# A change to a kernel

A Trainium2 kernel in raw Bass. Each change is traced through the code before it is run; then its result is given, and at the end why.

## The inputs

The reference program's inputs, by name, type and shape:

~~~text
L0_attn_x: float32 [32, 512, 256]
L0_attn_Wq: float32 [256, 256]
L0_attn_bq: float32 [256]
L0_attn_Wk: float32 [256, 256]
L0_attn_bk: float32 [256]
L0_attn_Wv: float32 [256, 256]
L0_attn_bv: float32 [256]
L0_attn_Wo: float32 [256, 256]
L0_attn_bo: float32 [256]
L0_ffn_ln_gamma: float32 [256]
L0_ffn_ln_beta: float32 [256]
L0_ffn_fc1_q: int32 [256, 1024]
L0_ffn_fc1_scales: float32 [2, 1024]
L0_ffn_fc1_bias: float32 [1024]
L0_ffn_fc2_q: int32 [1024, 256]
L0_ffn_fc2_scales: float32 [8, 256]
L0_ffn_fc2_bias: float32 [256]
~~~

## The kernel

This version passes the check below. Parts that the changes do not touch are left out, as marked.

~~~python
from contextlib import ExitStack
import concourse.bass as bass
from concourse import mybir
import numpy as np
F32 = mybir.dt.float32
F32R = mybir.dt.float32r
I32 = mybir.dt.int32
ALU = mybir.AluOpType
ACT = mybir.ActivationFunctionType
P = 128
EPS = 1e-5
class Event:
    def __init__(self, sem, per, step=1, early=0):
        self.sem, self.per, self.step, self.early = sem, per, step, early
    def done(self, instruction):
        return instruction.then_inc(self.sem, self.step)
    def value(self, batch, k):
        return (batch + self.early) * (self.per * self.step) + (k + 1) * self.step
class Waiter:
    def __init__(self, engine, i):
        self.engine, self.i, self.known = engine, i, {}
    def alone(self, event, shift=0, k=None):
        self.need(event, shift, k)
        self.engine.sem_inc(self.idle, 1)
    def need(self, event, shift=0, k=None):
        k = event.per - 1 if k is None else k
        if self.known.get((id(event), shift), -1) >= k:
            return
        self.known[(id(event), shift)] = k
        value = event.value(self.i + shift, k)
        if not isinstance(value, int) or value > 0:
            self.engine.wait_ge(event.sem, value)
def build(nc, x, wq_t, bq, wk_t, bk, wv_t, bv, wo_t, bo, gamma, beta, q1, sc1, b1, q2, sc2, b2, out):
    B, S, D = x.shape
    F = q1.shape[1]
    HEADS = 16
    HD = D // HEADS
    C = S // P
    T = D // P
    HT = HEADS // T
    FT = F // P
    HALF = P // 2
    U = C * T
    HV = HT // 2
    G1, G2 = sc1.shape[0], sc2.shape[0]
    SLOTS = 4
# ... lines 47 to 49 left out
    with ExitStack() as ctx:
        def sb(name, shape, dtype=F32):
            return ctx.enter_context(nc.sbuf_tensor(name, shape, dtype))
        def bank(name):
            return ctx.enter_context(nc.psum_tensor(name, [P, 512], F32))
        def sem(name):
            return ctx.enter_context(nc.semaphore(name))
        w_hi = {n: sb(f"w{n}_hi", [P, T, D], F32R) for n in "qkvo"}
        w_lo = {n: sb(f"w{n}_lo", [P, T, D], F32R) for n in "qkvo"}
        w1_q = sb("w1_q", [P, T, F], F32R)
# ... lines 60 to 65 left out
        ones = sb("ones", [P, 1])
        table_warm = sb("table_warm", [P, 1])
# ... lines 68 to 71 left out
        scale_1 = sb("scale_1", [P, T, FT])
        bias_1 = sb("bias_1", [P, FT])
        beta_w1 = sb("beta_w1", [P, T, FT])
        bias_1in = sb("bias_1in", [P, FT])
        gamma_c, beta_c, bv_c = sb("gamma_c", [P, T]), sb("beta_c", [P, T]), sb("bv_c", [P, T])
        bias_o = sb("bias_o", [P, D])
# ... lines 78 to 83 left out
        phi_q, phi_k = sb("phi_q", [P, T, S]), sb("phi_k", [P, T, S])
        qk = sb("qk", [P, T, S])
        qh_hi, qh_lo = sb("qh_hi", [P, T, HV, S], F32R), sb("qh_lo", [P, T, HV, S], F32R)
        k_hi, k_lo = sb("k_hi", [P, T, S], F32R), sb("k_lo", [P, T, S], F32R)
# ... lines 88 to 103 left out
        def staged(ap, shape=None):
            ap = ap.rearrange("p a n -> p (a n)")
            return ap if shape is None else ap.rearrange("p (g n) -> p g n", n=shape[-1])
        w1_i = [staged(probs[t][:, :, :]) for t in range(T)]
        w2_i = [v_pad[:, 2 * n:2 * n + 2, :, :, :].rearrange("p c r a x -> p (c r a x)").rearrange("p (g n) -> p g n", n=D)
                for n in range(2)]
        sc2_b = [staged(silu_f[:, 2 * n:2 * n + 2, :], half_w2) for n in range(2)]
        w2_f = [hn2, res]
        num = [bank(f"num{t}") for t in range(T)]
        state_acc = bank("state_acc")
        sc = [bank(f"sc{r}") for r in range(2)]
        ring = [bank(f"ring{n}") for n in range(3)]
        USES = ["ht0", "v1", "ht1", "f1a", "f1b", "den0", "f2a", "f2b", "den1", "f3a", "f3b", "f4a", "f4b",
                "f5a", "f5b", "f6a", "f6b", "f7a", "f7b", "xt0", "xt1", "z0", "z1", "wo0", "wo1"]
        BORROWED = {"v0": state_acc, "kt0": sc[0], "kt1": sc[1], "f0a": num[0], "f0b": num[1]}
        FFN_USES = {"ht0", "ht1", "z0", "z1"} | {f"f{j}{ab}" for j in range(FT) for ab in "ab"}
        def qk_bank(is_q, m):
            return (sc, num)[m][is_q]
        def ring_bank(use):
            return BORROWED[use] if use in BORROWED else ring[USES.index(use) % 3]
        def ev(name, per, **more):
            return Event(sem(name), per, **more)
        load = ev("load", 1, step=16)
        ln1_st = ev("ln1_st", 1)
# ... lines 128 to 132 left out
        xt_pe, xt_h, xt_l = ev("xt_pe", T), ev("xt_h", T), ev("xt_l", T)
        qk_pe, qk_exp, qk_clip, phi = ev("qk_pe", 2 * T), ev("qk_exp", 2 * T), ev("qk_clip", 2 * T), ev("phi", 2 * T)
# ... lines 135 to 137 left out
        e_kh, e_kl, e_qh, e_ql = ev("e_kh", T), ev("e_kl", T), ev("e_qh", T), ev("e_ql", T)
        sc_pe, masked = ev("sc_pe", U), ev("masked", 2 * U)
        upd_pe, snap = ev("upd_pe", C - 1), ev("snap", C - 1)
        av_pe = ev("av_pe", U)
# ... lines 142 to 147 left out
        F_ = dict(early=1)
# ... lines 149 to 151 left out
        f_a, f_b = ev("f_a", FT, **F_), ev("f_b", FT, **F_)
        silu, sh, sl = ev("silu", FT, **F_), ev("sh", FT, **F_), ev("sl", FT, **F_)
        z_pe, e_out = ev("z_pe", C // 2, **F_), ev("e_out", C // 2, **F_)
        store = ev("store", 2, step=16, **F_)
        Waiter.idle = sem("idle")
        p_const, p_dma = sem("p_const"), sem("p_dma")
        p_wdma = {n: sem(f"p_wdma_{n}") for n in ("k", "q", "v", "o", "1", "2")}
        p_split_a, p_split_v, p_v, p_pe = sem("p_split_a"), sem("p_split_v"), sem("p_v"), sem("p_pe")
        LAST_READ = {
            "v1": (v_sb, 3), "ht0": (ht_l, 0), "ht1": (ht_l, 1), "den0": (den_sb, 0),
            "den1": (den_sb, 1), "z0": (e_out, 0), "z1": (e_out, 1), "wo0": (e_x1, 0), "wo1": (e_x1, 1),
            "xt0": (xt_l, 0), "xt1": (xt_l, 1),
        } | {f"f{j}{ab}": ((f_a, f_b)["ab".index(ab)], j) for j in range(FT) for ab in "ab"}
        def batch_shift(use):
            return -1 if use in FFN_USES else 1 if use in ("xt0", "xt1") else 0
        def free_bank(w, use, present):
            if use == "v0":
                w.need(snap, -1)
                return
            if use in ("kt0", "kt1"):
                w.need(phi, 0, int(use[-1]))
                return
            if use in ("f0a", "f0b"):
                w.need(*((phi, 0, 3) if "v1" in present else (attn, -1)))
                return
            n = USES.index(use)
            m = n - 1
            while True:
                earlier = m < 0
                other = USES[m % len(USES)]
                shift = batch_shift(other) - earlier
                exists = other in present or (earlier and not (isinstance(w.i, int) and w.i + shift >= B))
                if USES.index(other) % 3 == USES.index(use) % 3 and exists:
                    event, k = LAST_READ[other]
                    w.need(event, shift, k)
                    return
                m -= 1
        def pe_split3(e, target, pairs):
            n = 0
            for (lh, ll), (rh, rl) in pairs:
                for a, b in ((lh, rh), (lh, rl), (ll, rh)):
                    last = e.matmul(target, a, b, start=(n == 0), stop=(n == 3 * len(pairs) - 1))
                    n += 1
            return last
        def pe_projection(e, w, n, m, s):
            if m:
                w.need(attn, s - 1)
            else:
                w.need(masked, s - 1)
            cols = slice(m * P, (m + 1) * P)
            last = pe_split3(e, qk_bank("kq".index(n), m)[:, :], [
                ((w_hi[n][:, t, cols], w_lo[n][:, t, cols]), (xt_hi[:, t, :], xt_lo[:, t, :])) for t in range(T)])
            qk_pe.done(last)
        def pe_tokens(e, w, n, lhs, use, present, event):
            free_bank(w, use, present)
            for h in range(2):
                toks = slice((2 * int(use[-1]) + h) * P, (2 * int(use[-1]) + h + 1) * P)
                last = pe_split3(e, ring_bank(use)[:, h * D:(h + 1) * D], [
                    ((lhs[0][:, t, toks], lhs[1][:, t, toks]), (w_hi[n][:, t, :], w_lo[n][:, t, :])) for t in range(T)])
            event.done(last)
        def pe_transposes(e, w, src, t, use, present, event):
            free_bank(w, use, present)
            for c in range(C):
                last = e.transpose(ring_bank(use)[:, c * P:(c + 1) * P], src[:, c, t * P:(t + 1) * P], ident[:, :])
            event.done(last)
        def pe_iteration(e, i, A, Fn, N):
            w = Waiter(e, i)
            present = {u for u in USES if (Fn if u in FFN_USES else N if u in ("xt0", "xt1") else A)}
            def x_transposes():
                w.need(xhat, 1)
                for t in range(T):
                    pe_transposes(e, w, x_hat, t, f"xt{t}", present, xt_pe)
            def ffn_in():
                w.need(e_hn2, -1)
                for t in range(T):
                    pe_transposes(e, w, hn2, t, f"ht{t}", present, ht_pe)
            def fc1(j):
                if not Fn:
                    return
                w.need(ht_l, -1)
                cols = slice(j * P, (j + 1) * P)
                for t in range(T):
                    use = f"f{j}{'ab'[t]}"
                    free_bank(w, use, present)
                    e.matmul(ring_bank(use)[:, :], w1_q[:, t, cols], gt_hi[:, t, :], start=True, stop=False)
                    f_pe.done(e.matmul(ring_bank(use)[:, :], w1_q[:, t, cols], gt_lo[:, t, :], start=False, stop=True))
            def fc2(c):
                if not Fn:
                    return
                w.need(sh, -1)
                w.need(sl, -1)
                n, h = divmod(c, 2)
                if h == 0:
                    free_bank(w, f"z{n}", present)
                toks = slice(c * P, (c + 1) * P)
                last = pe_split3(e, ring_bank(f"z{n}")[:, h * D:(h + 1) * D], [
                    ((s_hi[:, j, toks], s_lo[:, j, toks]), (w2_hi[:, j, :], w2_lo[:, j, :])) for j in range(FT)])
                if h:
                    z_pe.done(last)
            def k_transposes(n):
                w.need(phi, 0, 2)
                free_bank(w, f"kt{n}", present)
                for h in range(2):
                    for t in range(T):
                        c = 2 * n + h
                        last = e.transpose(ring_bank(f"kt{n}")[:, (h * T + t) * P:(h * T + t + 1) * P],
                                           phi_k[:, t, c * P:(c + 1) * P], ident[:, :])
                kt_pe.done(last)
            def scores(u):
                c, t = divmod(u, T)
                w.need(e_kl, 0, t)
                w.need(*((masked, 0, 2 * u - 1) if u else (kt_sb, 0)))
                toks = slice(c * P, (c + 1) * P)
                for n, (ks, qs) in enumerate(((k_hi, qh_hi), (k_lo, qh_hi), (k_hi, qh_lo))):
                    if n == 0:
                        w.need(e_qh, 0, t)
                    if n == 2:
                        w.need(e_ql, 0, t)
                    for r in range(2):
                        half = slice(r * HALF, (r + 1) * HALF)
                        last = e.matmul(sc[r][:, :], ks[half, t, toks], qs[half, t, :, toks],
                                        start=(n == 0), stop=(n == 2))
                sc_pe.done(last)
            def from_state(u):
                c, t = divmod(u, T)
                if c:
                    w.need(snap, 0, c - 1)
                    e.matmul(num[t][:, c * P:(c + 1) * P], state[:, (c - 1) % 2, t, :], phi_q[:, t, c * P:(c + 1) * P],
                             start=False, stop=False, skip_group_check=True)
            def update_state(c):
                w.need(kt_sb, 0, c // 2)
                w.need(v_sb, 0, max(c, 1))
                if c:
                    w.need(snap, 0, c - 1)
                for t in range(T):
                    last = e.matmul(state_acc[:, t * P:(t + 1) * P], k_tok[:, c, t * P:(t + 1) * P],
                                    v_pad[:, c, t * HT // 2:(t + 1) * HT // 2, 0:4:3, :],
                                    start=(c == 0 and t == 0), stop=True, skip_group_check=True)
                upd_pe.done(last)
            def values(u):
                c, t = divmod(u, T)
                w.need(masked, 0, 2 * u + 1)
                w.need(v_sb, 0, c)
                if c == 0:
                    w.need(phi, 0)
                    if Fn:
                        w.need(f_b, -1, 0)
                for odd in range(2):
                    for pair in range(HT // 2):
                        last = e.matmul(
                            num[t][32 * pair:32 * pair + 32, c * P:(c + 1) * P],
                            v_pad[:, c, t * HT // 2 + pair, 2 * odd:2 * odd + 2, :],
                            probs[u % 2][:, 2 * pair + odd, :],
                            start=(c == 0 and odd == 0), stop=(odd == 1), skip_group_check=True)
                av_pe.done(last)
            def denominator(t):
                w.need(qkcum, 0, t)
                free_bank(w, f"den{t}", present)
                den_pe.done(e.matmul(ring_bank(f"den{t}")[:, :], head_ones[:, :], qk[:, t, :], start=True, stop=True))
            def project_v(n):
                if A:
                    w.need(xt_l)
                    pe_tokens(e, w, "v", (xt_hi, xt_lo), f"v{n}", present, v_pe)
            project_v(0)
            if Fn:
                ffn_in()
            project_v(1)
# ... lines 319 to 321 left out
            fc1(0)
            fc1(1)
            if A:
                update_state(0)
                scores(0)
                denominator(0)
            fc1(2)
            if A:
                scores(1)
                values(0)
                denominator(1)
            fc1(3)
            for u in range(2, U):
                if u < 6:
                    fc1(u + 2)
                elif u == 6 and N:
                    x_transposes()
                elif u == 7:
                    fc2(0)
                if A:
                    if u % T == 0 and u // T < C - 1:
                        update_state(u // T)
                    scores(u)
                    from_state(u - 1)
                    values(u - 1)
            fc2(1)
            if A:
                from_state(U - 1)
                values(U - 1)
            def project_kq(m):
                if N:
                    w.need(xt_l, 1)
                    pe_projection(e, w, "k", m, 1)
                    pe_projection(e, w, "q", m, 1)
            project_kq(0)
            if A:
                w.need(at_l)
                for n in range(2):
                    pe_tokens(e, w, "o", (gt_hi, gt_lo), f"wo{n}", present, wo_pe)
            project_kq(1)
            fc2(2)
            fc2(3)
        def ve_norm_x(e, w, s):
            w.need(load, s)
            for c in range(C):
                last = e.bn_stats(stats1[:, c, :], x_in[:, c, :])
            ln1_st.done(last)
            w.alone(ln1_st, s)
            for c in range(C):
                last = e.bn_aggr(mv1[:, c, :], stats1[:, c, :])
            ln1_mv.done(last)
            w.need(ln1_mv, s)
            ln1_ve.done(e.tensor_scalar(ve1[:, :], mv1[:, :, 1], EPS, None, ALU.add))
        def ve_x_hat(e, w, s):
            w.need(ln1_r, s)
            w.need(xt_pe, s - 1)
            for c in range(C):
                last = e.tensor_scalar(x_hat[:, c, :], x_in[:, c, :], mv1[:, c, 0:1], rstd1[:, c:c + 1],
                                       ALU.subtract, ALU.mult)
            xhat.done(last)
        def ve_lo(e, w, bank_, hi, lo, t, hi_event, shift, event):
            w.need(hi_event, shift, t)
            event.done(e.tensor_tensor(lo[:, t, :], bank_, hi[:, t, :].bitcast(F32), ALU.subtract))
        def ve_iteration(e, i, A, Fn, N):
            w = Waiter(e, i)
            def features(n, s):
                m, is_q = n // 2, n % 2
                w.need(qk_exp, s, n)
                w.need(av_pe, s - 1)
                dst = phi_q if is_q else phi_k
                phi.done(e.scalar_tensor_tensor(
                    out=dst[:, m, :], in0=qk_bank(is_q, m)[:, :], scalar=bias_qk1[:, 1 - is_q, m:m + 1],
                    in1=clip[:, n % 2, :], op0=ALU.add, op1=ALU.max))
            def features_(n):
                if N:
                    features(n, 1)
            def cumulate(t, s):
                w.need(phi, s, 2 * t)
                w.need(attn, s - 1)
                kcum.done(e.tensor_tensor_scan(qk[:, t, :], ones[:, 0:1].to_broadcast([P, S]), phi_k[:, t, :], 0.0,
                                               ALU.mult, ALU.add))
            def split_lo(t, s):
                w.need(sc_pe, s - 1)
                w.need(e_kh, s, t)
                e_kl.done(e.tensor_tensor(k_lo[:, t, :], phi_k[:, t, :], k_hi[:, t, :].bitcast(F32), ALU.subtract))
                w.need(e_qh, s, t)
                for v in range(HV):
                    last = e.scalar_tensor_tensor(
                        out=qh_lo[:, t, v, :], in0=phi_q[:, t, :], scalar=head_col[:, v:v + 1],
                        in1=qh_hi[:, t, v, :].bitcast(F32), op0=ALU.mult, op1=ALU.subtract)
                e_ql.done(last)
            def ffn_sum(j):
                if not Fn:
                    return
                w.need(f_a, -1, j)
                w.need(f_pe, -1, T * j + 1)
                slot = silu_f[:, j % SLOTS, :]
                f_b.done(e.scalar_tensor_tensor(out=slot, in0=ring_bank(f"f{j}b")[:, :], scalar=scale_1[:, 1, j:j + 1],
                                                in1=slot, op0=ALU.mult, op1=ALU.add))
            def mask(u):
                w.need(sc_pe, 0, u)
                if u >= 2:
                    w.need(av_pe, 0, u - 2)
                else:
                    w.need(av_pe, -1)
                for r in range(2):
                    masked.done(e.tensor_tensor(
                        probs[u % 2][:, r * HV:(r + 1) * HV, :], sc[r][:, :].rearrange("p (h q) -> p h q", h=HV),
                        causal[:, None, :].to_broadcast([P, HV, P]), ALU.mult))
            def snapshot(c):
                w.need(upd_pe, 0, c)
                if c >= 2:
                    w.need(av_pe, 0, T * c - 1)
                else:
                    w.need(av_pe, -1)
                snap.done(e.tensor_tensor(state[:, c % 2, :, :], state_acc[:, 0:T * P].rearrange("p (t f) -> p t f", t=T),
                                          head_ones[:, None, :].to_broadcast([P, T, P]), ALU.mult))
            def reciprocals(t, n):
                w.need(den_sb, 0, t)
                part = qk[:, t, n * P:(n + 1) * P]
                rden.done(e.reciprocal(part, part))
            def final(n):
                w.need(z_pe, -1, n)
                w.need(e_res, -1)
                cs = slice(2 * n, 2 * n + 2)
                e_out.done(e.scalar_tensor_tensor(
                    out=res[:, cs, :], in0=ring_bank(f"z{n}")[:, :].rearrange("p (c d) -> p c d", c=2), scalar=0.5,
                    in1=res[:, cs, :], op0=ALU.mult, op1=ALU.add))
            if Fn:
                for t in range(T):
                    w.need(ht_h, -1, t)
                    ht_l.done(e.scalar_tensor_tensor(
                        out=gt_lo[:, t, :], in0=ring_bank(f"ht{t}")[:, :], scalar=gamma_c[:, t:t + 1],
                        in1=gt_hi[:, t, :].bitcast(F32), op0=ALU.mult, op1=ALU.subtract))
            if A:
                split_lo(1, 0)
            ffn_sum(0)
            ffn_sum(1)
            if A:
                snapshot(0)
                mask(0)
            ffn_sum(2)
            if Fn:
                w.need(store, -2)
                for c in range(C):
                    last = e.tensor_scalar(res[:, c, :], x1[:, c, :], mv2[:, c, 0:1], tiny[:, 1, c:c + 1],
                                           ALU.subtract, ALU.mult)
                e_hn.done(last)
            if A:
                mask(1)
                reciprocals(0, 0)
            if N:
                ve_norm_x(e, w, 1)
            ffn_sum(3)
            for u in range(2, U):
                if A:
                    if u == U - 1:
                        reciprocals(T - 1, C - 1)
                if N and u == U - 1:
                    for t in range(T):
                        ve_lo(e, w, ring_bank(f"xt{t}")[:, :], xt_hi, xt_lo, t, xt_h, 1, xt_l)
                if A:
                    mask(u)
                    if u % T == 1 and u // T < C - 1:
                        snapshot(u // T)
                    reciprocals(*divmod(u - 1, C))
                if u < 6:
                    ffn_sum(u + 2)
                if N and u == 3:
                    ve_x_hat(e, w, 1)
            def attention(t):
                w.need(rden)
                w.need(av_pe, 0, U - T + t)
                attn.done(e.tensor_tensor(qk[:, t, :], num[t][:, :], qk[:, t, :], ALU.mult))
            if A:
                attention(0)
                ve_lo(e, w, qk[:, 0, :], gt_hi, gt_lo, 0, at_h, 0, at_l)
                attention(1)
                ve_lo(e, w, qk[:, 1, :], gt_hi, gt_lo, 1, at_h, 0, at_l)
            features_(0)
            if Fn:
                final(0)
            features_(1)
            if A:
                w.need(e_xb)
                w.need(e_res, -1)
                for n in range(2):
                    w.need(wo_pe, 0, n)
                    cs = slice(2 * n, 2 * n + 2)
                    e_x1.done(e.tensor_tensor(x1[:, cs, :], ring_bank(f"wo{n}")[:, :].rearrange("p (c d) -> p c d", c=2),
                                              xb[:, cs, :], ALU.add))
                w.need(e_x1)
                for c in range(C):
                    last = e.bn_stats(stats2[:, c, :], x1[:, c, :])
                ln2_v.done(last)
                w.alone(ln2_v, 0, 0)
                for c in range(C):
                    last = e.bn_aggr(mv2[:, c, :], stats2[:, c, :])
                ln2_v.done(last)
                w.need(ln2_v, 0, 1)
                ln2_v.done(e.tensor_scalar(tiny[:, 0, :], mv2[:, :, 1], EPS, None, ALU.add))
                w.need(ln2_p, 0, 0)
                ln2_v.done(e.tensor_tensor(tiny[:, 2, :], tiny[:, 1, :], tiny[:, 1, :], ALU.mult))
                w.need(ln2_v, 0, 3)
                ln2_v.done(e.tensor_tensor(tiny[:, 2, :], tiny[:, 2, :], mv2[:, :, 1], ALU.mult))
                w.need(ln2_v, 0, 4)
                ln2_v.done(e.tensor_scalar(tiny[:, 3, :], tiny[:, 2, :], EPS, None, ALU.add))
                if N:
                    cumulate(0, 1)
                w.need(ln2_p, 0, 1)
                ln2_v.done(e.tensor_tensor(tiny[:, 5, :], tiny[:, 4, :], tiny[:, 1, :], ALU.mult))
                w.need(ln2_v)
                w.need(ht_pe, -1)
                for c in range(C):
                    last = e.tensor_scalar(hn2[:, c, :], x1[:, c, :], mv2[:, c, 0:1], tiny[:, 5, c:c + 1],
                                           ALU.subtract, ALU.mult)
                e_hn2.done(last)
            elif N:
                cumulate(0, 1)
            if N:
                split_lo(0, 1)
            features_(2)
            features_(3)
            if N:
                cumulate(1, 1)
            if Fn:
                final(1)
        def ac_iteration(e, i, A, Fn, N):
            w = Waiter(e, i)
            def transposed_hi(use, t, pe_event, hi, shift, event):
                w.need(pe_event, shift, t)
                event.done(e.activation(hi[:, t, :], ring_bank(use)[:, :], ACT.Copy))
            def ffn_scaled(j):
                if not Fn:
                    return
                w.need(f_pe, -1, T * j)
                if j >= SLOTS:
                    w.need(sl, -1, j - SLOTS)
                else:
                    w.need(sl, -2)
                f_a.done(e.activation(silu_f[:, j % SLOTS, :], ring_bank(f"f{j}a")[:, :], ACT.Identity,
                                      bias=bias_1[:, j:j + 1], scale=scale_1[:, 0, j:j + 1]))
            def ffn_silu(j):
                if not Fn:
                    return
                slot = silu_f[:, j % SLOTS, :]
                w.need(f_b, -1, j)
                silu.done(e.activation(slot, slot, ACT.Silu))
                w.need(silu, -1, j)
                w.need(z_pe, -2)
                sh.done(e.activation(s_hi[:, j, :], slot, ACT.Copy))
            def split_hi(t, s):
                w.need(sc_pe, s - 1)
                w.need(phi, s, 2 * t + 1)
                e_kh.done(e.activation(k_hi[:, t, :], phi_k[:, t, :], ACT.Copy))
                for v in range(HV):
                    last = e.activation(qh_hi[:, t, v, :], phi_q[:, t, :], ACT.Copy, scale=head_col[:, v:v + 1])
                e_qh.done(last)
            def exponentials(t, s):
                for n in (2 * t, 2 * t + 1):
                    m, is_q = n // 2, n % 2
                    w.need(qk_pe, s, n)
                    if n >= 2:
                        w.need(phi, s, n - 2)
                    else:
                        w.need(phi, s - 1)
                    part = clip[:, n % 2, :]
                    qk_clip.done(e.activation(part, qk_bank(is_q, m)[:, :], ACT.Relu,
                                              bias=bias_qkm[:, 1 - is_q, m:m + 1], scale=-1.0))
                    w.need(qk_clip, s, n)
                    qk_exp.done(e.activation(part, part, ACT.Exp, scale=-1.0))
# ... lines 593 to 614 left out
            ffn_scaled(0)
            ffn_scaled(1)
            ffn_silu(0)
            if A:
                w.need(den_pe, 0, 0)
                den_sb.done(e.activation(qk[:, 0, :], ring_bank("den0")[:, :], ACT.Copy))
            ffn_scaled(2)
            ffn_silu(1)
            if A:
                w.need(den_pe, 0, 1)
                den_sb.done(e.activation(qk[:, 1, :], ring_bank("den1")[:, :], ACT.Copy))
            for j in range(3, FT):
                ffn_scaled(j)
                ffn_silu(j - 1)
            ffn_silu(FT - 1)
            if N:
                for t in range(T):
                    w.need(v_pe, 0)
                    transposed_hi(f"xt{t}", t, xt_pe, xt_hi, 1, xt_h)
            if A:
                for t in range(T):
                    w.need(attn, 0, t)
                    w.need(f_pe, -1)
                    at_h.done(e.activation(gt_hi[:, t, :], qk[:, t, :], ACT.Copy))
            if N:
                e.activation(table_warm[:, 0:1], ones[:, 0:1], ACT.Exp)
                for t in range(T):
                    exponentials(t, 1)
                    split_hi(t, 1)
        def po_norm(e, w, s):
            w.need(ln1_ve, s)
            w.need(xhat, s - 1)
            ln1_r.done(e.tensor_tensor(rstd1[:, :], ve1[:, :], minus_half[:, :], ALU.pow))
        def po_xb(e, w, s):
            w.need(load, s)
            w.need(e_x1, s - 1)
            if isinstance(w.i, int) and w.i < 0:
                e.wait_ge(p_v, V_BIAS_O)
            e_xb.done(e.tensor_tensor(xb[:, :, :], x_in[:, :, :], bias_o[:, None, :].to_broadcast([P, C, D]), ALU.add))
        def po_iteration(e, i, A, Fn, N):
            w = Waiter(e, i)
            def ffn_lo(j):
                if not Fn:
                    return
                w.need(sh, -1, j)
                w.need(z_pe, -2)
                sl.done(e.tensor_tensor(s_lo[:, j, :], silu_f[:, j % SLOTS, :], s_hi[:, j, :].bitcast(F32), ALU.subtract))
# ... lines 662 to 666 left out
            ffn_lo(3)
            if Fn:
                w.need(e_hn, -1)
                res_a.done(e.tensor_tensor(res[:, :, :], x1[:, :, :], res[:, :, :], ALU.add))
            ffn_lo(4)
            ffn_lo(5)
            if Fn:
                w.need(res_a, -1)
                e_res.done(e.tensor_tensor(res[:, :, :], res[:, :, :], bias_2[:, None, :].to_broadcast([P, C, D]), ALU.add))
            ffn_lo(6)
            ffn_lo(7)
            if A:
                w.need(ln2_v, 0, 2)
                ln2_p.done(e.tensor_tensor(tiny[:, 1, :], tiny[:, 0, :], minus_half[:, :], ALU.pow))
                w.need(ln2_v, 0, 5)
                ln2_p.done(e.tensor_tensor(tiny[:, 4, :], tiny[:, 3, :], minus_half[:, :], ALU.pow))
            if N:
                for t in range(T):
                    w.need(kcum, 1, t)
                    w.need(phi, 1, 2 * t + 1)
                    qkcum.done(e.tensor_tensor(qk[:, t, :], qk[:, t, :], phi_q[:, t, :], ALU.mult))
                po_xb(e, w, 1)
        def sp_load(e, w, s, batch):
            w.need(xhat, s - 1)
            w.need(e_xb, s - 1)
            load.done(e.dma_start(x_in[:, :, :], x_v[batch]))
        def sp_iteration(e, i, A, Fn, N, N2):
            w = Waiter(e, i)
            if N2:
                sp_load(e, w, 2, i + 2)
            if Fn:
                for n in range(2):
                    w.need(e_out, -1, n)
                    cs = slice(2 * n, 2 * n + 2)
                    store.done(e.dma_start(out_v[i - 1][:, cs, :], res[:, cs, :]))
        def run(e, iteration, **kinds):
            iteration(e, 0, True, False, True)
            with e.Fori(1, B - 1) as i:
                iteration(e, i, True, True, True)
            iteration(e, B - 1, True, True, False)
            iteration(e, B, False, True, False)
        def early(e, *events):
            for v in events:
                e.sem_inc(v.sem, v.per * v.step)
        block = ctx.enter_context(nc.Block())
        WORDER = "kqvo"
        DMAS = 10
        V_BIAS_O, V_W2, V_W1 = 4, 5, 6
        CONSTS = 6 + 6 + 1 + 1
        def stage_of(n):
            return stage_qkvo[n][:, 0:T, 0:D]
        @block.sync
        def _(e):
            e.dma_start(x_in[:, :, :], x_v[0]).then_inc(load.sem, 16)
            src = {"q": wq_t, "k": wk_t, "v": wv_t, "o": wo_t}
            for n in WORDER:
                e.dma_start(stage_of(n), src[n].rearrange("(t p) n -> p t n", p=P)).then_inc(p_wdma[n], 16)
            for t in range(T):
                e.dma_start(w1_i[t].bitcast(I32), q1[t * P:(t + 1) * P, :]).then_inc(p_wdma["1"], 16)
            for n in range(2):
                e.dma_start(w2_i[n].bitcast(I32), q2[n * F // 2:(n + 1) * F // 2, :].rearrange("(g p) n -> p g n", p=P))\
                    .then_inc(p_wdma["2"], 16)
                e.dma_start(sc2_b[n],
                            sc2[n * FT // 2:(n + 1) * FT // 2, :].rearrange("(a g) n -> a g n", a=1)
                            .to_broadcast([P, FT // 2, D])).then_inc(p_wdma["2"], 16)
            early(e, store)
            w = Waiter(e, -1)
# ... lines 734 to 742 left out
        def _(e):
            with nc.allow_non_contiguous_dma("small bias vectors, a feature per partition"):
                for dst, src in ((bias_qk[:, 0, :], bq), (bias_qk[:, 1, :], bk), (gamma_c[:, :], gamma),
                                 (beta_c[:, :], beta), (bv_c[:, :], bv), (bias_1in[:, :], b1),
                                 *((scale_1[:, t, :], sc1[t]) for t in range(T))):
                    e.dma_start(dst, src.rearrange("(t p) -> p t", p=P)).then_inc(p_dma, 16)
            e.dma_start(bias_o[:, :], bo.rearrange("(a d) -> a d", a=1).to_broadcast([P, D])).then_inc(p_dma, 16)
            e.dma_start(bias_2[:, :], b2.rearrange("(a d) -> a d", a=1).to_broadcast([P, D])).then_inc(p_dma, 16)
            for n in WORDER:
                e.wait_ge(p_wdma[n], 16)
                e.activation(w_hi[n][:, :, :], stage_of(n), ACT.Copy).then_inc(p_split_a, 1)
            early(e, ht_h, silu, sh, f_a)
            ac_iteration(e, -1, False, False, True)
            e.wait_ge(p_v, V_W2)
            for n in range(2):
                e.activation(w2_hi[:, n * FT // 2:(n + 1) * FT // 2, :], w2_f[n][:, :, :], ACT.Copy)\
# ... lines 759 to 761 left out
        def _(e):
            for tile_, value in ((ident, 0.0), (head_ones, 1.0), (causal, 1.0), (head_one, 1.0)):
                e.memset(tile_[:], value).then_inc(p_const, 1)
            e.memset(ones[:, :], 1.0).then_inc(p_const, 1)
            e.memset(minus_half[:, :], -0.5).then_inc(p_const, 1)
            e.wait_ge(p_const, 6)
            n = 6
            def select(ap, compare, base, pattern, mult, fill):
                nonlocal n
                e.affine_select(out=ap, in_=ap, compare_op=compare, fill=fill, base=base, pattern=pattern,
                                channel_multiplier=mult).then_inc(p_const, 1)
                n += 1
                e.wait_ge(p_const, n)
# ... lines 775 to 780 left out
            select(causal[:, :], ALU.is_ge, 0, [[1, P]], -1, 0.0)
            e.tensor_tensor(head_col[:, :], head_one[:, 0:HV], head_one[:, HV:HT], ALU.add).then_inc(p_const, 1)
            early(e, res_a, e_res, sl)
            po_iteration(e, -1, False, False, True)
            e.wait_ge(p_v, V_W2)
            e.memset(v_pad[:, :, :, :, :], 0.0).then_inc(p_const, 1)
            run(e, po_iteration)
        @block.vector
        def _(e):
            e.wait_ge(p_dma, 16 * DMAS)
            e.tensor_scalar(bias_qk1[:, :, :], bias_qk[:, :, :], 1.0, None, ALU.add).then_inc(p_v, 1)
            e.tensor_scalar(bias_qkm[:, :, :], bias_qk[:, :, :], -1.0, None, ALU.mult).then_inc(p_v, 1)
            e.tensor_scalar(bias_2[:, :], bias_2[:, :], 0.5, None, ALU.mult).then_inc(p_v, 1)
            for k, n in enumerate(WORDER):
                e.wait_ge(p_split_a, k + 1)
                e.tensor_tensor(w_lo[n][:, :, :], stage_of(n), w_hi[n][:, :, :].bitcast(F32), ALU.subtract)\
                    .then_inc(p_split_v, 1)
            early(e, ht_l, f_b, e_out, e_hn)
            ve_iteration(e, -1, False, False, True)
            e.wait_ge(p_pe, 1)
            e.tensor_tensor(bias_o[:, :], ring[0][:, 0:D], bias_o[:, :], ALU.add).then_inc(p_v, 1)
            e.wait_ge(p_wdma["2"], 16 * 4)
            for n in range(2):
                last = e.scalar_tensor_tensor(out=w2_f[n][:, :, :], in0=w2_i[n].bitcast(I32), scalar=-128.0,
                                              in1=sc2_b[n], op0=ALU.add, op1=ALU.mult)
            last.then_inc(p_v, 1)
            e.wait_ge(p_wdma["1"], 16 * T)
            for t in range(T):
                last = e.tensor_scalar(w1_q[:, t, :], w1_i[t].bitcast(I32), -128.0, None, ALU.add)
            last.then_inc(p_v, 1)
            e.wait_ge(p_pe, 2)
            e.tensor_tensor(beta_w1[:, :, :], ring[1][:, 0:T * FT].rearrange("p (t j) -> p t j", t=T), scale_1[:, :, :],
                            ALU.mult).then_inc(p_v, 1)
            e.wait_ge(p_v, V_W1 + 1)
            e.tensor_tensor(beta_w1[:, 0, :], beta_w1[:, 0, :], beta_w1[:, 1, :], ALU.add).then_inc(p_v, 1)
            e.wait_ge(p_v, V_W1 + 2)
            e.tensor_tensor(bias_1[:, :], beta_w1[:, 0, :], bias_1in[:, :], ALU.add).then_inc(p_v, 1)
            for n in range(2):
                e.wait_ge(p_split_a, len(WORDER) + 1 + n)
                rows = slice(n * FT // 2, (n + 1) * FT // 2)
                last = e.tensor_tensor(w2_lo[:, rows, :], w2_f[n][:, :, :], w2_hi[:, rows, :].bitcast(F32), ALU.subtract)
            last.then_inc(p_split_v, 1)
            run(e, ve_iteration)
        @block.tensor
        def _(e):
            e.wait_ge(p_const, 7)
            early(e, ht_pe, f_pe, z_pe)
            e.wait_ge(p_dma, 16 * DMAS)
            e.wait_ge(p_wdma["o"], 16)
            for t in range(T):
                last = e.matmul(ring[0][:, 0:D], bv_c[:, t:t + 1].to_broadcast([P, P]), stage_of("o")[:, t, :],
                                start=(t == 0), stop=(t == T - 1))
            last.then_inc(p_pe, 1)
            e.wait_ge(p_split_v, 2)
            pe_iteration(e, -1, False, False, True)
            e.wait_ge(p_v, V_W1)
            for t in range(T):
                for j in range(FT):
                    last = e.matmul(ring[1][:, t * FT + j:t * FT + j + 1], w1_q[:, t, j * P:(j + 1) * P].bitcast(F32),
                                    beta_c[:, t:t + 1], start=True, stop=True)
            last.then_inc(p_pe, 1)
            e.wait_ge(p_v, V_W1 + 1)
            e.wait_ge(p_split_v, len(WORDER))
            e.wait_ge(p_const, CONSTS)
            run(e, pe_iteration)
_INS = ["x", "wq_t", "bq", "wk_t", "bk", "wv_t", "bv", "wo_t", "bo", "gamma", "beta", "q1", "sc1", "b1", "q2", "sc2", "b2"]
def kernel(L0_attn_x, L0_attn_Wq, L0_attn_bq, L0_attn_Wk, L0_attn_bk, L0_attn_Wv, L0_attn_bv, L0_attn_Wo, L0_attn_bo,
# ... lines 848 to 858 left out
    for name in _INS:
        a = np.ascontiguousarray(values[name])
        arrays[f"in_{name}"] = a
        args.append(nc.dram_tensor(f"in_{name}", a.shape, mybir.dt.from_np(a.dtype), kind="ExternalInput").ap())
    out = nc.dram_tensor("out", arrays["in_x"].shape, F32, kind="ExternalOutput").ap()
# ... lines 864 to 867 left out
~~~

## The check

Each version is built for the chip and then run in the instruction-level simulator with its race detector on. The run must end, and the outputs must be finite and agree with the reference within bounds. A version can fail by a data race, a semaphore race, a deadlock, NaN or inf, wrong values, a read of memory that it has not written, or a refusal by the build. The simulator fills memory that was never written with NaN and refuses most reads of bytes that still belong to an earlier tile.

## Change 1, to the kernel above

~~~diff
--- before.py
+++ after.py
@@ -114,11 +114,12 @@
         sc = [bank(f"sc{r}") for r in range(2)]
         ring = [bank(f"ring{n}") for n in range(3)]
         USES = ["ht0", "v1", "ht1", "f1a", "f1b", "den0", "f2a", "f2b", "den1", "f3a", "f3b", "f4a", "f4b",
-                "f5a", "f5b", "f6a", "f6b", "f7a", "f7b", "xt0", "xt1", "z0", "z1", "wo0", "wo1"]
+                "f5a", "f5b", "f6a", "f6b", "xt0", "xt1", "f7a", "f7b", "k0", "q0", "z0", "z1", "wo0", "wo1"]
+        NEXT_USES = {"xt0", "xt1", "k0", "q0"}
         BORROWED = {"v0": state_acc, "kt0": sc[0], "kt1": sc[1], "f0a": num[0], "f0b": num[1]}
         FFN_USES = {"ht0", "ht1", "z0", "z1"} | {f"f{j}{ab}" for j in range(FT) for ab in "ab"}
         def qk_bank(is_q, m):
-            return (sc, num)[m][is_q]
+            return num[is_q] if m else ring_bank("kq"[is_q] + "0")
         def ring_bank(use):
             return BORROWED[use] if use in BORROWED else ring[USES.index(use) % 3]
         def ev(name, per, **more):
@@ -160,16 +161,16 @@
         LAST_READ = {
             "v1": (v_sb, 3), "ht0": (ht_l, 0), "ht1": (ht_l, 1), "den0": (den_sb, 0),
             "den1": (den_sb, 1), "z0": (e_out, 0), "z1": (e_out, 1), "wo0": (e_x1, 0), "wo1": (e_x1, 1),
-            "xt0": (xt_l, 0), "xt1": (xt_l, 1),
+            "xt0": (xt_l, 0), "xt1": (xt_l, 1), "k0": (phi, 0), "q0": (phi, 1),
         } | {f"f{j}{ab}": ((f_a, f_b)["ab".index(ab)], j) for j in range(FT) for ab in "ab"}
         def batch_shift(use):
-            return -1 if use in FFN_USES else 1 if use in ("xt0", "xt1") else 0
+            return -1 if use in FFN_USES else 1 if use in NEXT_USES else 0
         def free_bank(w, use, present):
             if use == "v0":
                 w.need(snap, -1)
                 return
             if use in ("kt0", "kt1"):
-                w.need(phi, 0, int(use[-1]))
+                w.need(masked, -1)
                 return
             if use in ("f0a", "f0b"):
                 w.need(*((phi, 0, 3) if "v1" in present else (attn, -1)))
@@ -193,11 +194,11 @@
                     last = e.matmul(target, a, b, start=(n == 0), stop=(n == 3 * len(pairs) - 1))
                     n += 1
             return last
-        def pe_projection(e, w, n, m, s):
+        def pe_projection(e, w, n, m, s, present):
             if m:
                 w.need(attn, s - 1)
             else:
-                w.need(masked, s - 1)
+                free_bank(w, n + "0", present)
             cols = slice(m * P, (m + 1) * P)
             last = pe_split3(e, qk_bank("kq".index(n), m)[:, :], [
                 ((w_hi[n][:, t, cols], w_lo[n][:, t, cols]), (xt_hi[:, t, :], xt_lo[:, t, :])) for t in range(T)])
@@ -216,7 +217,7 @@
             event.done(last)
         def pe_iteration(e, i, A, Fn, N):
             w = Waiter(e, i)
-            present = {u for u in USES if (Fn if u in FFN_USES else N if u in ("xt0", "xt1") else A)}
+            present = {u for u in USES if (Fn if u in FFN_USES else N if u in NEXT_USES else A)}
             def x_transposes():
                 w.need(xhat, 1)
                 for t in range(T):
@@ -308,6 +309,11 @@
                 w.need(qkcum, 0, t)
                 free_bank(w, f"den{t}", present)
                 den_pe.done(e.matmul(ring_bank(f"den{t}")[:, :], head_ones[:, :], qk[:, t, :], start=True, stop=True))
+            def project_kq(m):
+                if N:
+                    w.need(xt_l, 1)
+                    pe_projection(e, w, "k", m, 1, present)
+                    pe_projection(e, w, "q", m, 1, present)
             def project_v(n):
                 if A:
                     w.need(xt_l)
@@ -330,30 +336,24 @@
                 scores(1)
                 values(0)
                 denominator(1)
-            fc1(3)
             for u in range(2, U):
-                if u < 6:
-                    fc1(u + 2)
-                elif u == 6 and N:
+                if u == 6 and N:
                     x_transposes()
-                elif u == 7:
-                    fc2(0)
+                if u < 7:
+                    fc1(u + 1)
+                else:
+                    project_kq(0)
                 if A:
                     if u % T == 0 and u // T < C - 1:
                         update_state(u // T)
                     scores(u)
                     from_state(u - 1)
                     values(u - 1)
-            fc2(1)
+            fc2(0)
             if A:
                 from_state(U - 1)
                 values(U - 1)
-            def project_kq(m):
-                if N:
-                    w.need(xt_l, 1)
-                    pe_projection(e, w, "k", m, 1)
-                    pe_projection(e, w, "q", m, 1)
-            project_kq(0)
+            fc2(1)
             if A:
                 w.need(at_l)
                 for n in range(2):
@@ -387,7 +387,7 @@
             def features(n, s):
                 m, is_q = n // 2, n % 2
                 w.need(qk_exp, s, n)
-                w.need(av_pe, s - 1)
+                w.need(av_pe, s - 1, U - T + m)
                 dst = phi_q if is_q else phi_k
                 phi.done(e.scalar_tensor_tensor(
                     out=dst[:, m, :], in0=qk_bank(is_q, m)[:, :], scalar=bias_qk1[:, 1 - is_q, m:m + 1],
@@ -400,16 +400,15 @@
                 w.need(attn, s - 1)
                 kcum.done(e.tensor_tensor_scan(qk[:, t, :], ones[:, 0:1].to_broadcast([P, S]), phi_k[:, t, :], 0.0,
                                                ALU.mult, ALU.add))
-            def split_lo(t, s):
-                w.need(sc_pe, s - 1)
-                w.need(e_kh, s, t)
-                e_kl.done(e.tensor_tensor(k_lo[:, t, :], phi_k[:, t, :], k_hi[:, t, :].bitcast(F32), ALU.subtract))
+            def split_lo(t, s, heads=range(HV)):
+                w.need(sc_pe, s - 1, U - T + t)
                 w.need(e_qh, s, t)
-                for v in range(HV):
+                for v in heads:
                     last = e.scalar_tensor_tensor(
                         out=qh_lo[:, t, v, :], in0=phi_q[:, t, :], scalar=head_col[:, v:v + 1],
                         in1=qh_hi[:, t, v, :].bitcast(F32), op0=ALU.mult, op1=ALU.subtract)
-                e_ql.done(last)
+                if v == HV - 1:
+                    e_ql.done(last)
             def ffn_sum(j):
                 if not Fn:
                     return
@@ -454,7 +453,7 @@
                         out=gt_lo[:, t, :], in0=ring_bank(f"ht{t}")[:, :], scalar=gamma_c[:, t:t + 1],
                         in1=gt_hi[:, t, :].bitcast(F32), op0=ALU.mult, op1=ALU.subtract))
             if A:
-                split_lo(1, 0)
+                split_lo(1, 0, range(HV // 2, HV))
             ffn_sum(0)
             ffn_sum(1)
             if A:
@@ -472,7 +471,6 @@
                 reciprocals(0, 0)
             if N:
                 ve_norm_x(e, w, 1)
-            ffn_sum(3)
             for u in range(2, U):
                 if A:
                     if u == U - 1:
@@ -480,13 +478,15 @@
                 if N and u == U - 1:
                     for t in range(T):
                         ve_lo(e, w, ring_bank(f"xt{t}")[:, :], xt_hi, xt_lo, t, xt_h, 1, xt_l)
+                    features_(0)
+                    features_(1)
                 if A:
                     mask(u)
                     if u % T == 1 and u // T < C - 1:
                         snapshot(u // T)
                     reciprocals(*divmod(u - 1, C))
-                if u < 6:
-                    ffn_sum(u + 2)
+                if u < 7:
+                    ffn_sum(u + 1)
                 if N and u == 3:
                     ve_x_hat(e, w, 1)
             def attention(t):
@@ -498,10 +498,11 @@
                 ve_lo(e, w, qk[:, 0, :], gt_hi, gt_lo, 0, at_h, 0, at_l)
                 attention(1)
                 ve_lo(e, w, qk[:, 1, :], gt_hi, gt_lo, 1, at_h, 0, at_l)
-            features_(0)
             if Fn:
                 final(0)
-            features_(1)
+            if N:
+                split_lo(0, 1)
+                cumulate(0, 1)
             if A:
                 w.need(e_xb)
                 w.need(e_res, -1)
@@ -520,14 +521,14 @@
                 ln2_v.done(last)
                 w.need(ln2_v, 0, 1)
                 ln2_v.done(e.tensor_scalar(tiny[:, 0, :], mv2[:, :, 1], EPS, None, ALU.add))
+                features_(2)
                 w.need(ln2_p, 0, 0)
                 ln2_v.done(e.tensor_tensor(tiny[:, 2, :], tiny[:, 1, :], tiny[:, 1, :], ALU.mult))
                 w.need(ln2_v, 0, 3)
                 ln2_v.done(e.tensor_tensor(tiny[:, 2, :], tiny[:, 2, :], mv2[:, :, 1], ALU.mult))
                 w.need(ln2_v, 0, 4)
                 ln2_v.done(e.tensor_scalar(tiny[:, 3, :], tiny[:, 2, :], EPS, None, ALU.add))
-                if N:
-                    cumulate(0, 1)
+                features_(3)
                 w.need(ln2_p, 0, 1)
                 ln2_v.done(e.tensor_tensor(tiny[:, 5, :], tiny[:, 4, :], tiny[:, 1, :], ALU.mult))
                 w.need(ln2_v)
@@ -536,16 +537,15 @@
                     last = e.tensor_scalar(hn2[:, c, :], x1[:, c, :], mv2[:, c, 0:1], tiny[:, 5, c:c + 1],
                                            ALU.subtract, ALU.mult)
                 e_hn2.done(last)
-            elif N:
-                cumulate(0, 1)
-            if N:
-                split_lo(0, 1)
-            features_(2)
-            features_(3)
+            else:
+                features_(2)
+                features_(3)
             if N:
                 cumulate(1, 1)
             if Fn:
                 final(1)
+            if N:
+                split_lo(1, 1, range(HV // 2))
         def ac_iteration(e, i, A, Fn, N):
             w = Waiter(e, i)
             def transposed_hi(use, t, pe_event, hi, shift, event):
@@ -571,7 +571,7 @@
                 w.need(z_pe, -2)
                 sh.done(e.activation(s_hi[:, j, :], slot, ACT.Copy))
             def split_hi(t, s):
-                w.need(sc_pe, s - 1)
+                w.need(sc_pe, s - 1, U - T + t)
                 w.need(phi, s, 2 * t + 1)
                 e_kh.done(e.activation(k_hi[:, t, :], phi_k[:, t, :], ACT.Copy))
                 for v in range(HV):
@@ -623,24 +623,28 @@
             if A:
                 w.need(den_pe, 0, 1)
                 den_sb.done(e.activation(qk[:, 1, :], ring_bank("den1")[:, :], ACT.Copy))
-            for j in range(3, FT):
+            for j in range(3, FT - 1):
                 ffn_scaled(j)
                 ffn_silu(j - 1)
-            ffn_silu(FT - 1)
             if N:
                 for t in range(T):
                     w.need(v_pe, 0)
                     transposed_hi(f"xt{t}", t, xt_pe, xt_hi, 1, xt_h)
+            ffn_scaled(FT - 1)
+            ffn_silu(FT - 2)
+            ffn_silu(FT - 1)
+            if N:
+                e.activation(table_warm[:, 0:1], ones[:, 0:1], ACT.Exp)
+                exponentials(0, 1)
+                split_hi(0, 1)
             if A:
                 for t in range(T):
                     w.need(attn, 0, t)
                     w.need(f_pe, -1)
                     at_h.done(e.activation(gt_hi[:, t, :], qk[:, t, :], ACT.Copy))
             if N:
-                e.activation(table_warm[:, 0:1], ones[:, 0:1], ACT.Exp)
-                for t in range(T):
-                    exponentials(t, 1)
-                    split_hi(t, 1)
+                exponentials(1, 1)
+                split_hi(1, 1)
         def po_norm(e, w, s):
             w.need(ln1_ve, s)
             w.need(xhat, s - 1)
@@ -675,6 +679,12 @@
                 e_res.done(e.tensor_tensor(res[:, :, :], res[:, :, :], bias_2[:, None, :].to_broadcast([P, C, D]), ALU.add))
             ffn_lo(6)
             ffn_lo(7)
+            def split_lo(t, s):
+                w.need(e_kh, s, t)
+                w.need(sc_pe, s - 1, U - T + t)
+                e_kl.done(e.tensor_tensor(k_lo[:, t, :], phi_k[:, t, :], k_hi[:, t, :].bitcast(F32), ALU.subtract))
+            if N:
+                split_lo(0, 1)
             if A:
                 w.need(ln2_v, 0, 2)
                 ln2_p.done(e.tensor_tensor(tiny[:, 1, :], tiny[:, 0, :], minus_half[:, :], ALU.pow))
@@ -685,6 +695,7 @@
                     w.need(kcum, 1, t)
                     w.need(phi, 1, 2 * t + 1)
                     qkcum.done(e.tensor_tensor(qk[:, t, :], qk[:, t, :], phi_q[:, t, :], ALU.mult))
+                split_lo(1, 1)
                 po_xb(e, w, 1)
         def sp_load(e, w, s, batch):
             w.need(xhat, s - 1)
~~~

### Trace

1. The hunks in order:
 - `USES` moves `xt0`,`xt1` before `f7a`,`f7b` and adds `k0`,`q0`; `qk_bank` for m=0 goes from `sc` to the three ring banks.
 - `LAST_READ`, `batch_shift`, `present` learn `k0`,`q0`; `kt0`/`kt1` now wait on `masked` of the batch before.
 - `pe_projection` for m=0 calls `free_bank`; `project_kq` is defined earlier.
 - PE loop: `fc1(u + 1)` for u<7, x transposes at u=6, `project_kq(0)` at u=7, `fc2(0)`, `fc2(1)` later.
 - DVE: `features` and `split_lo` wait for one `t`; the `k_lo` part leaves for Pool; `features_(0..3)`, `cumulate` and `split_lo` move; `ffn_sum(u + 1)` for u<7.
 - ACT: `xt` evacuation before `ffn_scaled(7)`; `exponentials(0,1)`, `split_hi(0,1)` before `at_h`.
 - Pool: new `split_lo` writing `k_lo`.

2. Sizes. Ring banks hold 512 fp32 and take `[:, h * D:(h + 1) * D]` for two h, and a full bank is copied to `xt_hi[:, t, :]`. So S=512, D=256, C=4, T=2, U=8, HV=4. `USES` reaches `f7b` and Pool issues `ffn_lo(7)`, so FT=8.

3. Ring assignment by index mod 3. ht0 0, v1 1, ht1 2, f1a 3, f1b 4, den0 5, f2a 6, f2b 7, den1 8, f3a 9, f3b 10, f4a 11, f4b 12, f5a 13, f5b 14, f6a 15, f6b 16, xt0 17, xt1 18, f7a 19, f7b 20, k0 21, q0 22, z0 23, z1 24, wo0 25, wo1 26. Predecessors in the same bank: xt0 (bank 2) after f5b; xt1 (bank 0) after f6a; f7a (bank 1) after f6b; f7b (bank 2) after xt0; k0 (bank 0) after xt1; q0 (bank 1) after f7a; z0 (bank 2) after f7b; z1 after k0; wo0 after q0; wo1 after z0. PE issues z1 after wo1, but in bank 0, where the next use is the next iteration's ht0; the order inside each bank holds.

4. First waits in iteration 0 (A and N, no Fn). q0 skips the absent f uses and falls back to v1, `(v_sb, 3)`; k0 waits `xt_l` k=1; wo1 falls back to xt0. `kt0` waits `masked` shift -1, value -16+16=0, so no wait; nothing has used `sc` by then. These close.

5. Does the Pool `split_lo` read settled bytes? It waits `e_kh` s,t; ACT issued that copy after `w.need(phi, s, 2 * t + 1)`, so `phi_k[:, t, :]` is written. It overwrites `k_lo` after `sc_pe` index 6+t of the old batch, the last scores of that t. All operands are SBUF, legal for Pool. The next `features` write to `phi_k` waits `av_pe`, behind scores that waited on `e_kl`. Closed.

6. Does the split of `qh_lo` keep its count? `split_lo(0,1)` covers four heads and increments `e_ql`. For t=1, heads 0,1 run at the end without an increment, heads 2,3 at the next start with one. Two increments per batch, as `T` requires. `scores(1)` waits for the second; the same queue's in-order completion covers the first half. Closed.

7. Does `features_(0)` at DVE u=7 stall? It needs `qk_exp` (ACT after `qk_pe`) and `av_pe` index 6. PE at u=7 issues `project_kq(0)`, then `scores(7)` needing `masked` 13 from `mask(6)`, then `values(6)`. All of that precedes `mask(7)`, so this point can proceed once u=7 is reached.

8. Prologue use of ring[0]. PE writes the `bias_o` product there (`ring[0][:, 0:D]`, `p_pe` 1), then runs `pe_iteration(e, -1, ...)`. DVE reads that bank only after `ve_iteration(e, -1, ...)`. In the passing code xt0, xt1 had indices 19, 20, banks 1 and 2, and k, q used `sc` and `num`. Now xt1 and k0 both land in ring[0]. No wait in PE's iteration -1 refers to `bias_o` having been read. The overwrite is ordered before the read: DVE passed `qk_exp`, which followed `qk_pe` of k0. So `bias_o` takes K projection values: finite and wrong, with no race. This spoils the outputs if the run reaches its end.

9. Steady iteration 1, PE at u=6: `x_transposes()`, then `fc1(7)`. f7a needs `f_b` 6, given by `ffn_sum(6)` at DVE u=5; it is issued. For f7b, `free_bank` finds m=17, xt0, present, not earlier, shift 1, and issues `w.need(xt_l, 1, 0)`. Value: (1+1)·2+1=5. Before that point `xt_l` holds 4, two from the prologue and two from iteration 0. No earlier shift-1 `xt_l` need exists in this Waiter, so the wait is real.

10. Who raises `xt_l` to 5? Only `ve_lo(... xt_h, 1, xt_l)` on DVE, under `if N and u == U - 1`, that is at u=7. What does DVE do at u=6? `mask(6)`, `reciprocals(1, 1)`, then `if u < 7: ffn_sum(u + 1)`, which is `ffn_sum(7)`. It waits `f_a` 7 and then `w.need(f_pe, -1, T * j + 1)` with T*j+1=15.

11. Can that last wait be met otherwise? `early(e, ht_pe, f_pe, z_pe)` preloads one batch, 16 counts, matching early=1 (its definition line is left out). For i=1 the value is (0+1)·16+16=32. Iteration 0 runs no fc1. By the f7b wait PE has completed f0a through f7a, 15 counts, total 31. Only the second matmul of f7b gives 32.

12. Could ACT break the ring? It evacuates xt0 and xt1 to `xt_hi`, then runs `ffn_scaled(7)` from f7a; it raises `xt_h` and `f_a`, never `xt_l` or `f_pe`. So PE waits for `xt_l` before f7b, and DVE waits for f7b before its `xt_l` instruction. A wait on an engine's own stream holds what follows; the Trainium skill says each engine has its own instruction stream and VectorE's queue is strict FIFO, so `ve_lo` cannot overtake `ffn_sum(7)`. The cycle is closed on every schedule. The old order avoided it: f7 preceded xt in both lists and `ffn_sum(7)` ran at u=5.

13. Left-out parts of `pe_iteration`, `ac_iteration` and `po_iteration` are not needed: the two waits and the sole producers are printed, apart from any unseen `xt_l` increment, which the T-per-batch count leaves no room for.

14. Forecast: the clobbered `bias_o` would give wrong values at the end, but the run does not get there. The first iteration with both Fn and N stops with PE at f7b and DVE at `ffn_sum(7)`. No race or build refusal was found before it, so a deadlock is expected.

Verdict before the run: it deadlocks (chance of passing: 2 in 100).

### Result

The version deadlocked.

~~~text
DeadlockException: Deadlock detected!
simulate(): machine quiescent with 14 timeline(s) still parked — deadlock:
  Core 0: DVE waits for PE, PE waits for DVE.
  The program has branches, so an instruction said to be still to come may never run.
  Core 0: DVE is stuck at I-1163 (EventSemaphore, just before kernel.py:427): sc_pe (Sem124) is 14 and must be >= 15. PE I-1862 (Matmult, kernel.py:273) adds 1 on each pass of its loop, and PE is stuck in that loop at I-2040; 15 more instructions would add to it.
  Core 0: PE is stuck at I-2040 (Matmult, kernel.py:237): xt_l (Sem109) is 4 and must be >= 5. DVE I-1180 (TensorTensor, kernel.py:384) would add 1, but comes 9 inst
~~~

## Trying a fix

Step 9 gives PE's `xt_l` 4, needing 5. DVE stops before step 12's `ffn_sum(7)`: `mask(6)` needs `sc_pe` 8+7=15, and `scores(6)` follows `fc1(7)`. `xt_l` must precede `mask(6)`. The message is cut. Step 8's hidden `bias_o` clobber needs a bank idle throughout the prologue: `sc[0]`.

~~~diff
--- before.py
+++ after.py
@@ -476,7 +476,8 @@
                     if u == U - 1:
                         reciprocals(T - 1, C - 1)
-                if N and u == U - 1:
+                if N and u == U - 2:
                     for t in range(T):
                         ve_lo(e, w, ring_bank(f"xt{t}")[:, :], xt_hi, xt_lo, t, xt_h, 1, xt_l)
+                if N and u == U - 1:
                     features_(0)
                     features_(1)
@@ -810,5 +811,5 @@
             ve_iteration(e, -1, False, False, True)
             e.wait_ge(p_pe, 1)
-            e.tensor_tensor(bias_o[:, :], ring[0][:, 0:D], bias_o[:, :], ALU.add).then_inc(p_v, 1)
+            e.tensor_tensor(bias_o[:, :], sc[0][:, 0:D], bias_o[:, :], ALU.add).then_inc(p_v, 1)
             e.wait_ge(p_wdma["2"], 16 * 4)
             for n in range(2):
@@ -840,5 +841,5 @@
             e.wait_ge(p_wdma["o"], 16)
             for t in range(T):
-                last = e.matmul(ring[0][:, 0:D], bv_c[:, t:t + 1].to_broadcast([P, P]), stage_of("o")[:, t, :],
+                last = e.matmul(sc[0][:, 0:D], bv_c[:, t:t + 1].to_broadcast([P, P]), stage_of("o")[:, t, :],
                                 start=(t == 0), stop=(t == T - 1))
             last.then_inc(p_pe, 1)
~~~

At u=6 `ve_lo` needs only `xt_h`, which rests on PE's transposes and on `ffn_sum(5)`, issued at u=4; so f7b, `scores(6)` and `mask(6)` follow. Counts are unchanged. `sc[0]` is first reused after PE's wait for `V_W1`, behind the `bias_o` read. The earlier `features_` and Pool's `split_lo` trace cleanly. The remaining risk is a fault the deadlock hid, or memory shared in left-out lines. Chance of passing: 80 in 100.

The patched version passed the check.

The pass confirms that `ve_lo` at `U - 2` ends the deadlock and that nothing else the check tests fails; it was not run on a chip. It cures both faults by the code, though neither hunk was tested alone. "`xt_l` must precede `mask(6)`" holds only while `fc1(7)` stands before `scores(6)`. `mask(6)` now queues behind both `ve_lo`, so behind ACT's `xt` copies.

## Why change 1 failed

Rule, from the code and the message: neither stream passes its own wait, so the instruction that frees a ring bank may not stand behind a wait for work that PE issues after the bank's next use. The original kernel listed `f7a`, `f7b` before `xt0` and ran `fc1(7)` at u=5. The second rule: a bank that holds a product may not be written by a later use until that product has been read. Before the change, no prologue use wrote `ring[0]` between the `bias_o` product and its read.

The waits are the kernel's own semaphore instructions, so a chip would hang too.

The trace in hindsight. The forecast was right. Steps 9 and 10 decided it.

Step 14 is false: "DVE at `ffn_sum(7)`". DVE stops earlier, at `mask(6)`. Step 12's "DVE waits for f7b" holds of the code but is not the wait that DVE had reached; step 10 listed `mask(6)` without its wait. The `f_pe` cycle of step 11 (31 of 32) also exists in the code, but lies behind `mask(6)`; the patched version puts `ve_lo` ahead of `ffn_sum(7)` too, so it goes with the first.

The message bears on step 13's doubt about an unseen `xt_l` increment: it names the `ve_lo` instruction. Step 8's overwritten `bias_o` product lies in the prologue, so by the code it had already happened, but the run stopped before any output could show it. The patched version moves the product to `sc[0]`, so no run shows the wrong values either.

Step 1's "the three ring banks" should be two: `k0` and `q0` take only `ring[0]` and `ring[1]`, as step 3's indices give.

To carry over. When uses of a rotating bank are reordered, work out each use's new predecessor in its bank and check that the reader which frees it does not come, on its own engine, after a wait for work queued behind the new use.
